# A change to a kernel

A Trainium2 kernel in raw Bass. Each change is traced through the code before it is run; then its result is given, and at the end why.

## The kernel

This version passes the check below. Parts that the changes do not touch are left out, as marked.

~~~python
import concourse.bass as bass
from concourse import mybir
from contextlib import ExitStack
import numpy as np
F32 = mybir.dt.float32
BF16 = mybir.dt.bfloat16
U32 = mybir.dt.uint32
ACT = mybir.ActivationFunctionType
ALU = mybir.AluOpType
AX = mybir.AxisListType.X
BATCH, SEQ, DIM = 32, 64, 256
TOKENS = BATCH * SEQ
P = 128
TILES = TOKENS // P
TG = 4
GROUPS = TILES // TG
GTOK = TG * P
# ... lines 18 to 22 left out
NGRP, TOPG, TOP0 = 4, 2, 4
E1, I1, TOP1 = 8, 1024, 2
# ... lines 25 to 46 left out
class Count:
    primed, base = False, 0
    def __init__(self, es, nc, name, per=1, step=1):
        self.sem, self.per, self.step = es.enter_context(nc.semaphore(name)), per, step
# ... lines 51 to 53 left out
class Banks:
# ... lines 55 to 63 left out
    def done(self, i):
        engine = self.uses[i][1]
# ... lines 66 to 76 left out
PAIRS = TILES // 2
PTOK = 2 * P
RG = 4
def pair_tiles(p):
    return slice(2 * p, 2 * p + 2)
def row_scores(nc, S, still, moving, pair_in_group):
    for t in range(2):
        for m in range(KC):
            for r in range(RG):
                rows = slice(32 * r, 32 * r + 32)
# ... lines 87 to 92 left out
def layer0(nc, es, io, fx):
    PJ, SB, OB = fx.PJ, fx.SB, fx.OB
    X, XTA = fx.X, fx.XT
    ROUNDS = PAIRS + 2
# ... lines 97 to 100 left out
    fill = {(i, s): [] for i in range(-1, ROUNDS) for s in range(4)}
# ... lines 102 to 142 left out
    def sem(name):
        return es.enter_context(nc.semaphore("l0_" + name))
# ... lines 145 to 147 left out
    ld_x, ld_xt, ld_c = (count(n, step=16) for n in ("ld_x", "ld_xt", "ld_c"))
# ... lines 149 to 156 left out
    with ExitStack() as mem:
        def sb(name, shape):
            return mem.enter_context(nc.sbuf_tensor("l0_" + name, shape, F32))
# ... lines 160 to 174 left out
        W, WX, WT = sb("W", [P, RG, 4 * P]), sb("WX", [P, RG, 4 * P]), sb("WT", [P, RG, 4, P])
        O, OT, O2, OT2 = sb("O", [P, 2, DIM]), sb("OT", [P, KC, PTOK]), sb("O2", [P, 2, DIM]), sb("OT2", [P, KC, PTOK])
        XT = sb("XT", [P, KC, PTOK])
# ... lines 178 to 182 left out
        with nc.Block() as block:
            @block.sync
            def _(sp):
# ... lines 186 to 189 left out
                def load(g):
                    if g:
                        pj.wait_full(sp, ("la_v", g - 1, 1))
                    sp.dma_start(XTIN[:], io["xT"][:, g * GTOK:(g + 1) * GTOK].rearrange(
                        "(m p) t -> p m t", p=P)).then_inc(ld_xt.sem, 16)
                    if g:
                        pj.wait_full(sp, ("xa_v", g - 1, 1))
                    sp.dma_start(CT[:], io["cT"][:, g * GTOK:(g + 1) * GTOK].rearrange(
                        "(m p) t -> p m t", p=P)).then_inc(ld_c.sem, 16)
                    sp.dma_start(X[:, g * TG:(g + 1) * TG, :], io["x"][g * GTOK:(g + 1) * GTOK, :].rearrange(
                        "(t p) d -> p t d", p=P)).then_inc(ld_x.sem, 16)
# ... lines 201 to 215 left out
            def _(pool):
# ... lines 217 to 219 left out
                for b in range(2):
                    for a in range(2):
                        half = slice(a * SEQ, (a + 1) * SEQ)
# ... lines 223 to 225 left out
                own = fx.pool_steps
# ... lines 227 to 268 left out
            def _(act):
# ... lines 270 to 303 left out
                def exps(j, which):
                    act.wait_ge(q_root.sem, q_root.at(j))
                    for r in which:
                        act.wait_ge(xs_used.sem, xs_used.at(j, r))
                        for t in range(2):
                            part = WX[:, r, t * PTOK:(t + 1) * PTOK]
# ... lines 310 to 351 left out
            def _(dve):
                own = fx.dve_steps
# ... lines 354 to 374 left out
                def inputs(i, s):
                    for use in fill[i, s]:
# ... lines 377 to 388 left out
                        elif name == "la_v":
                            both = slice(2 * n, 2 * n + 2)
                            for s in range(PER):
                                half = slice(s * SEQ, (s + 1) * SEQ)
# ... lines 393 to 403 left out
                        else:
                            for a in range(2):
                                half = slice(a * SEQ, (a + 1) * SEQ)
# ... lines 407 to 412 left out
                def outputs(p, full, done, to, extra):
                    for t in range(2):
# ... lines 415 to 422 left out
                        nc.vector.tensor_tensor(to(t), got[:, :, :, 0:16],
                                                sums.unsqueeze(3).broadcast_to([P, 8, 2, 16]),
                                                ALU.mult).then_inc(done.sem, 1)
# ... lines 426 to 437 left out
                def apply(p, n, rooted, done):
                    dve.wait_ge(rooted.sem, rooted.at(p))
                    for t in range(2):
                        x = X[:, 2 * p + t, :]
                        nc.vector.tensor_scalar(x, x, mv[:, n, t, 0:1], rs[:, n, t:t + 1], ALU.subtract,
                                                ALU.mult).then_inc(done.sem, 1)
# ... lines 444 to 453 left out
                for i in range(ROUNDS):
# ... lines 455 to 478 left out
                    if la(i):
                        if i % 2 == 0:
                            dve.wait_ge(ld_x.sem, ld_x.at(i // 2))
# ... lines 482 to 498 left out
            def _(pe):
# ... lines 500 to 587 left out
                for i in range(ROUNDS):
# ... lines 589 to 598 left out
                    if xa(i):
# ... lines 600 to 605 left out
                        row_scores(nc, SB, lambda rows, m, t, s: QX[rows, m, t * P + s * SEQ:t * P + (s + 1) * SEQ],
                                   lambda rows, m, seq: KX[rows, gx % 2, m, seq], j % 2).then_inc(xs_full.sem, 1)
# ... lines 608 to 686 left out
class Route:
    def __init__(self, es, nc, mem, kept, x, e, k, groups, slot_tiles, steps):
# ... lines 689 to 694 left out
        self.slot = sb("slot", [P, TILES, e])
# ... lines 696 to 703 left out
        self.past, self.own, self.low, self.lim = (sb(n, [P, e]) for n in ("past", "own", "low", "lim"))
        self.need, self.key, self.exp, self.rank, self.after = (sb(n, [P, 1]) for n in
                                                                ("need", "key", "exp", "rank", "after"))
# ... lines 707 to 709 left out
        self.tslot, self.texp, self.tneed = (self.table[:, i, :] for i in range(3))
# ... lines 711 to 714 left out
        self.placed = sem("placed")
# ... lines 716 to 719 left out
    def on_pe(self, nc, pe, before, ones, rank_bank, total_bank):
# ... lines 721 to 724 left out
        nc.tensor.matmul(total_bank[:, 0:n], ones[:], flat, start=True, stop=True).then_inc(self.counted, 1)
# ... lines 726 to 733 left out
    def on_dve(self, nc, dve, logits, tri, last_first, thresholds, rank_bank, total_bank, meanwhile=None):
# ... lines 735 to 789 left out
        count, slots = self.upto[:, TILES - 1, :], dst[:, pad:]
# ... lines 791 to 810 left out
        v.tensor_copy(self.pos[:], self.posf[:]).then_inc(self.placed, 1)
    def order_on_dve(self, nc, dve, slot_no, ident, tile_row, key_bank, table_bank, fill=None, fills=((), ())):
# ... lines 813 to 843 left out
        for i in fills[1]:
            fill(i)
        dve.wait_ge(self.counted, 3)
        v.tensor_copy(self.table[:].rearrange("p i n -> p (i n)"), table_bank[:, 0:3 * n]).then_inc(self.placed, 1)
    def order_on_pe(self, nc, pe, ones, key_bank, table_bank, between=None):
        pe.wait_ge(self.steps.sem, self.key_step)
        nc.tensor.matmul(key_bank[:, 0:P], ones[:], self.diag[:], start=True, stop=True).then_inc(self.counted, 1)
        if between:
            between()
# ... lines 853 to 859 stand in the diff
        do(dve, v.tensor_tensor(c, self.upto, each(self.low[:]), ALU.is_gt))
        do(dve, v.tensor_tensor(c, c, each(self.own[:]), ALU.mult))
        do(dve, v.tensor_reduce(self.req[:], c, AX, ALU.add))
# ... lines 863 to 884 stand in the diff
                step(i * 4 + b, b, None)
        if visit:
            visit()
        done = at
    for j in range(n - PEEL, n):
        step(j, j % 4, n - 1 - j)
# ... lines 891 to 904 stand in the diff
    own(pool, nc.gpsimd.tensor_tensor(x, x, rows[:, 0], ALU.add))
    own(pool, nc.gpsimd.tensor_tensor(x, x, rows[:, 1], ALU.add))
def moe0(nc, es, io, fx):
    NT = fx.NS0
# ... lines 909 to 914 stand in the diff
        def sem(name):
            return es.enter_context(nc.semaphore("m0_" + name))
        r = Route(es, nc, mem, (fx.pos0, fx.wt0), "r0_", E0, TOP0, NGRP, NT, fx.dve_steps)
        W13 = sb("W13", [P, KC, E0, IW])
        W2A, W2B = sb("W2A", [P, E0, DIM]), sb("W2B", [P, E0, DIM])
        S13, S2 = sb("S13", [P, KC, 2, SC * P]), sb("S2", [P, SC, DIM])
        GS, US, HS_T = sb("GS", [P, 2, GTOK]), sb("US", [P, 2, GTOK]), sb("HS", [P, 2, SC, GTOK])
        Z = sb("Z", [P, TILES, DIM])
        XG, XGT = sb("XG", [P, 4, DIM]), sb("XGT", [P, 2, KC * P])
        SG, H, HT = sb("SG", [P, 2, I0]), sb("H", [P, 2, I0]), sb("HT", [P, 2, 2, P])
        Y = sb("Y", [P, 2, DIM])
        BT, BH, BU, BY = fx.PJ, fx.SB[0:2], fx.SB[2:4], fx.OB
        ld_sh, ld_w, padded = sem("ld_sh"), sem("ld_w"), sem("padded")
        sh_full, sh_used, sh_h = sem("sh_full"), sem("sh_used"), sem("sh_h")
        z_full, z_used = sem("z_full"), sem("z_used")
        sent, in_place, z_added = [sem(f"sent{b}") for b in range(2)], sem("in_place"), sem("z_added")
        slots, rows_out = (x.rearrange("(s p) d -> p s d", p=P) for x in (fx.xs, fx.ys))
        ld_x = [sem(f"ld_x{b}") for b in range(4)]
        t_full, t_used = sem("t_full"), sem("t_used")
# ... lines 934 to 937 left out
        due, gathered = sem("due"), [sem(f"gathered{b}") for b in range(2)]
        with nc.Block() as block:
            @block.sync
            def _(sp):
# ... lines 942 to 950 left out
                    sp.dma_start(S2[lo:lo + n, c, :], io["w2"][at:at + n, E0 + e, :]).then_inc(ld_sh, 16)
                for m in range(KC):
                    sp.dma_start(W13[:, m], io["w13"][m, :, 0:E0, :]).then_inc(ld_w, 16)
                sp.dma_start(W2A[:], io["w2"][0:P, 0:E0, :]).then_inc(ld_w, 16)
# ... lines 955 to 973 stand in the diff
            @block.gpsimd
            def _(pool):
                nc.gpsimd.memset(S13[:, :, :, HS:], 0.0)
                nc.gpsimd.memset(S2[:, SC - 1, :], 0.0).then_inc(padded, 1)
                nc.gpsimd.memset(HT[:], 0.0)
                nc.gpsimd.memset(W2B[:], 0.0).then_inc(padded, 1)
                for n in range(POOL_GATES):
                    g, c = divmod(n, SC)
# ... lines 982 to 984 left out
                    nc.gpsimd.tensor_tensor(HS_T[:, g % 2, c, :], GS[:, n % 2, :], US[:, n % 2, :],
                                            ALU.mult).then_inc(sh_h, 1)
                pool.wait_ge(fx.slots_zeroed, 32)
                pool.wait_ge(r.placed, 1)
# ... lines 989 to 1019 stand in the diff
                act.wait_ge(padded, 2)
                for g in range(GROUPS):
                    for c in range(SC):
                        n = SC * g + c
# ... lines 1024 to 1029 left out
                    for p in range(2 * (g - 1), 2 * g) if g else ():
                        act.wait_ge(z_full, p + 1)
                        nc.scalar.activation(Z[:, pair_tiles(p), :], BY[p % 2][:].rearrange("p (t d) -> p t d", t=2),
                                             ACT.Copy).then_inc(z_used, 1)
                for p in range(PAIRS - 2, PAIRS):
                    act.wait_ge(z_full, p + 1)
                    nc.scalar.activation(Z[:, pair_tiles(p), :], BY[p % 2][:].rearrange("p (t d) -> p t d", t=2),
                                         ACT.Copy).then_inc(z_used, 1)
                def rows(j, b):
                    act.wait_ge(t_full, j + 5)
                    nc.scalar.activation(XGT[:, b % 2, :], BT[b % 2][:, 0:KC * P], ACT.Copy).then_inc(t_used, 1)
                def silu(j, b):
                    act.wait_ge(u_full, j + 1)
                    nc.scalar.activation(SG[:, b % 2, :], BU[b % 2][:, 0:I0], ACT.Silu).then_inc(gate, 1)
# ... lines 1044 to 1047 left out
                def store(j, b):
                    s = act.value_load(r.tslot[0:1, bass.ds(j, 1)], min_val=0, max_val=NT - 1)
                    act.wait_ge(y_used, j + 1)
                    act.dma_start(rows_out[:, bass.ds(s, 1), :], Y[:, b % 2, :].unsqueeze(1)).then_inc(stored[b % 2], 16)
                def step(j, b, ahead):
                    if follows(ahead, 3):
                        rows(j + 3, b + 3)
                    if follows(ahead, 2):
                        silu(j + 2, b + 2)
# ... lines 1057 to 1066 stand in the diff
            @block.vector
            def _(dve):
                def slot_numbers():
                    r.steps(dve, nc.vector.tensor_reduce(fx.slot_no[:, 1:2], fx.before[:], AX, ALU.add))
                    r.steps(dve, nc.vector.tensor_scalar(fx.slot_no[:, 0:1], fx.slot_no[:, 1:2], -1.0, float(P - 1),
# ... lines 1072 to 1075 left out
                dve.wait_ge(sh_h, POOL_GATES)
                def gated(n):
                    g, c = divmod(n, SC)
                    dve.wait_ge(sh_used, 2 * n + 2)
                    dve.wait_ge(z_full, 2 * (g - 1))
                    nc.vector.tensor_tensor(HS_T[:, g % 2, c, :], GS[:, n % 2, :], US[:, n % 2, :],
# ... lines 1082 to 1090 stand in the diff
                                            ALU.mult).then_inc(h_done, 1)
                def step(j, b, ahead):
                    if follows(ahead, 2):
                        product(j + 2, b + 2)
                    dve.wait_ge(y_full, j + 1)
                    dve.wait_ge(stored[b % 2], 8 * (j + (2 - b % 2)))
                    nc.vector.tensor_copy(Y[:, b % 2, :], BY[b % 2][:, 0:DIM]).then_inc(y_used, 1)
                product(0, 0)
                product(1, 1)
                tile_pipeline(dve, step, NT)
            @block.tensor
            def _(pe):
                pe.sem_inc(t_full, 4)
                pe.wait_ge(ld_sh, 8 * 16)
                def shared_up(g, parts=range(SC)):
                    for c in parts:
                        n = SC * g + c
                        for i in range(2):
                            if n:
                                pe.wait_ge(sh_used, 2 * n - 1 + i)
                            product(nc, BT[i][:], [S13[:, m, i, c * P:(c + 1) * P] for m in range(KC)],
                                    [fx.XT[:, m, g * GTOK:(g + 1) * GTOK] for m in range(KC)]).then_inc(sh_full, 1)
                def shared_down(g):
                    pe.wait_ge(sh_h, SC * (g + 1))
                    for i in range(2):
                        p = 2 * g + i
                        if p >= 2:
                            pe.wait_ge(z_used, p - 1)
                        for t in range(2):
                            tok = slice((2 * i + t) * P, (2 * i + t + 1) * P)
                            last = product(nc, BY[p % 2][:, t * DIM:(t + 1) * DIM],
                                           [HS_T[:, g % 2, c, tok] for c in range(SC)], [S2[:, c, :] for c in range(SC)])
                        last.then_inc(z_full, 1)
                shared_up(0)
                shared_up(1)
                shared_down(0)
                r.on_pe(nc, pe, fx.before, fx.ones, BH[0], BH[1])
# ... lines 1128 to 1137 stand in the diff
                    pe.wait_ge(ld_x[b], 4 * (j - b) + 16)
                    for m in range(KC):
                        last = nc.tensor.transpose(BT[b % 2][:, m * P:(m + 1) * P], XG[:, b, m * P:(m + 1) * P],
                                                   fx.ident[:])
                    last.then_inc(t_full, 1)
                def gate_up(j, b):
                    e = expert(j)
                    pe.wait_ge(t_used, j + 1)
                    for m in range(KC):
                        last = nc.tensor.matmul(BU[b % 2][:, 0:IW], XGT[:, b % 2, m * P:(m + 1) * P],
                                                W13[:, m, bass.ds(e, 1), :], start=m == 0, stop=m == KC - 1)
                    last.then_inc(u_full, 1)
                def turn_product(j, b):
                    pe.wait_ge(h_done, j + 1)
                    nc.tensor.transpose(BH[b % 2][:, 0:P], H[:, b % 2, 0:P], fx.ident[:])
                    nc.tensor.transpose(BH[b % 2][0:KI, P:2 * P], H[:, b % 2, P:I0], fx.ident[:]).then_inc(ht_full, 1)
                def step(j, b, ahead):
                    if follows(ahead, 3):
                        rows(j + 3, (b + 3) % 4)
                    if follows(ahead, 2):
                        gate_up(j + 2, b + 2)
                    if follows(ahead, 1):
                        turn_product(j + 1, b + 1)
                    e = expert(j)
                    if not follows(ahead, 2):
                        pe.wait_ge(y_used, j - 1)
                    pe.wait_ge(ht_used, j + 1)
                    nc.tensor.matmul(BY[b % 2][:, 0:DIM], HT[:, b % 2, 0, :], W2A[:, bass.ds(e, 1), :],
                                     start=True, stop=False)
                    nc.tensor.matmul(BY[b % 2][:, 0:DIM], HT[:, b % 2, 1, :], W2B[:, bass.ds(e, 1), :],
                                     start=False, stop=True).then_inc(y_full, 1)
                pe.wait_ge(r.placed, 3)
                pe.wait_ge(ld_w, 64)
                pe.wait_ge(sh_used, 2 * SC * GROUPS)
                pe.wait_ge(z_used, PAIRS)
# ... lines 1173 to 1179 left out
def layer1(nc, es, io, fx):
    PJ, SB, OB, X = fx.PJ, fx.SB, fx.OB, fx.X
    ROUNDS = range(-1, PAIRS + 2)
# ... lines 1183 to 1202 left out
    def sem(name):
        return es.enter_context(nc.semaphore("l1_" + name))
# ... lines 1205 to 1207 left out
    gathered, combined = [sem(f"gathered{b}") for b in range(2)], sem("combined")
# ... lines 1209 to 1216 left out
    q_squared, h_gelu = count("q_squared"), sem("h_gelu")
    NLOADS = 8 * 16
    with ExitStack() as mem:
        def sb(name, shape, dt=F32):
            return mem.enter_context(nc.sbuf_tensor("l1_" + name, shape, dt))
# ... lines 1222 to 1227 left out
        XT, XTX, XTR = (sb(n, [P, KC, PTOK]) for n in ("XT", "XTX", "XTR"))
# ... lines 1229 to 1231 left out
        WX = sb("WX", [P, 2, RG, KC, 4, SEQ])
# ... lines 1233 to 1237 left out
        SS, R = sb("SS", [P, 2, 2, H32]), sb("R", [P, 2, 2, H32])
        HR = sb("HR", [P, TOKENS])
        mx, den, den2 = sb("mx", [P, RG, 8]), sb("den", [P, 2, H16]), sb("den2", [P, 2, H32])
        st, mv, rs = sb("st", [P, 3, 2, 6]), sb("mv", [P, 3, 2, 2]), sb("rs", [P, 3, 2])
        with nc.Block() as block:
# ... lines 1243 to 1247 left out
                sp.dma_start(rw2[:], io["rw2"]).then_inc(ld_n, 16)
                for m in range(KC):
                    sp.dma_start(CT[:, m, :], io["cT"][m * P:(m + 1) * P, :]).then_inc(ld_c, 16)
            @block.gpsimd
# ... lines 1252 to 1258 stand in the diff
                    pool.sem_inc(combined, 1)
                def norm_root(n, p):
                    pool.wait_ge(ln_stats[n].sem, ln_stats[n].at(p))
                    own(pool, nc.gpsimd.tensor_scalar(rs[:, n], mv[:, n, :, 1], EPS_LN, None, ALU.add))
# ... lines 1263 to 1268 left out
                for a in range(2):
                    half = slice(a * SEQ, (a + 1) * SEQ)
# ... lines 1271 to 1301 left out
            def _(act):
# ... lines 1303 to 1318 left out
                for i in ROUNDS:
# ... lines 1320 to 1366 left out
                    if has(i + 1):
                        use = ("sa_v", i + 1)
                        pj.wait_full(act, use)
                        for a in range(2):
                            half = slice(a * SEQ, (a + 1) * SEQ)
# ... lines 1372 to 1379 left out
                    if i == PAIRS + 1:
                        pj.wait_emptied(act, ("r1_h", PAIRS - 2))
                        for lo in range(0, (PAIRS - 1) * PTOK, GTOK):
                            part = HR[:, lo:min(lo + GTOK, (PAIRS - 1) * PTOK)]
                            last = nc.scalar.activation(part, part, ACT.Gelu)
                        last.then_inc(h_gelu, 1)
# ... lines 1386 to 1401 left out
                    if has(i):
                        use = ("xb_v", i)
                        pj.wait_full(act, use)
                        for a in range(2):
                            half = slice(a * SEQ, (a + 1) * SEQ)
# ... lines 1407 to 1416 left out
            def _(dve):
                own = fx.dve_steps
# ... lines 1419 to 1422 left out
                nc.vector.tensor_copy(one_hot[:], fx.ident[:]).then_inc(masked, 1)
                nc.vector.tensor_copy(past[:], fx.cneg[:]).then_inc(masked, 1)
                def whole(p):
                    if 2 * p + 1 >= EARLY:
                        dve.wait_ge(combined, 2 * p + 2 - EARLY)
# ... lines 1428 to 1448 left out
                def outputs(p, full, done, to, sums, h, d):
                    for t in range(2):
# ... lines 1451 to 1454 left out
                        nc.vector.tensor_tensor(to[:, t], got[:, :, :, 0:d],
                                                total.unsqueeze(3).broadcast_to([P, h // 2, 2, d]),
                                                ALU.mult).then_inc(done.sem, 1)
                own_order = O[:].rearrange("p t (n s d) -> p t n s d", s=2, d=D16)
                cross_order = O2[:].rearrange("p t (s n d) -> p t n s d", s=2, d=D32)
                def head_sums(n, squares, done):
                    nc.vector.tensor_reduce(SS[:, n].rearrange("p t h -> p (t h)"),
                                            squares[:].rearrange("p t (h d) -> p (t h) d", d=D32), AX,
                                            ALU.add).then_inc(done.sem, 1)
# ... lines 1464 to 1517 left out
                for n, lo, hi in ((0, 0, TILES - 2), (1, TILES - 2, TILES)):
                    use = ("r1_logit", n)
                    pj.wait_full(dve, use)
                    nc.vector.tensor_copy(fx.LG1[:, lo:hi, :], pj.bank(use)[:, 0:(hi - lo) * E1].rearrange(
                        "p (t e) -> p t e", e=E1)).then_inc(pj.emptied["D"], 1)
            @block.tensor
            def _(pe):
# ... lines 1525 to 1545 left out
                def cross_scores(j, t):
                    for m in range(KC):
                        for s in range(PER):
                            tok = slice(t * P + s * SEQ, t * P + (s + 1) * SEQ)
                            for r in range(RG):
                                rows = slice(32 * r, 32 * r + 32)
# ... lines 1552 to 1554 left out
                for i in ROUNDS:
                    j = i - 1
                    if has(i):
# ... lines 1558 to 1563 left out
                        for t in range(2):
                            for m in range(KC):
                                at = (2 * t + m) * P
                                for s in range(PER):
                                    tok = slice(t * P + s * SEQ, t * P + (s + 1) * SEQ)
                                    for r in range(RG):
                                        rows = slice(32 * r, 32 * r + 32)
# ... lines 1571 to 1644 left out
                    if i == PAIRS + 1:
                        use = ("r1_logit", 0)
                        pj.before_fill(pe, use)
                        pe.wait_ge(h_gelu, 1)
# ... lines 1649 to 1682 left out
                    if has(i):
                        pe.wait_ge(ln_done[1].sem, ln_done[1].at(i, 1))
                        turn_pair(("xb_xtr", i), X[:, pair_tiles(i), :])
# ... lines 1686 to 1689 left out
                pj.wait_emptied(pe, ("r1_h", PAIRS - 1))
                for t in range(2):
                    last = nc.tensor.matmul(pj.bank(use)[:, t * E1:(t + 1) * E1],
                                            HR[:, (TILES - 2 + t) * P:(TILES - 1 + t) * P], rw2[:], start=True, stop=True)
                last.then_inc(pj.full, 1)
# ... lines 1695 to 1702 stand in the diff
        def sem(name):
            return es.enter_context(nc.semaphore("m1_" + name))
        X = fx.X
        r = Route(es, nc, mem, (fx.pos1, fx.wt1), "r1_", E1, TOP1, 0, NS, fx.dve_steps)
        AC, ZB, ACT_T = sb("AC", [P, TILES, E2]), sb("ZB", [P, DIM]), sb("ACT_T", [P, GROUPS, GTOK])
        ZP = sb("ZP", [P, E1, DIM])
        w1, w2 = sb("w1", [P, WB, KC, I1]), sb("w2", [P, E1, CH, DIM])
        b1 = sb("b1", [P, WB, CH])
        b1T, b2 = sb("b1T", [P, E1, CH]), sb("b2", [P, DIM])
        g1T, eye = sb("g1T", [P, E1, CH]), sb("eye", [P, E1, E2])
        XG, XGT = sb("XG", [P, 4, DIM]), sb("XGT", [P, 2, KC * P])
        HT, Y = sb("HT", [P, 2, CH, P]), sb("Y", [P, 2, DIM])
        GA = sb("GA", [P, TILES, TOP1, DIM])
        used, term = sb("used", [P, TOP1, E1]), sb("term", [P, TILES, E1])
        st, mv, rs = sb("st", [P, TILES, 6]), sb("mv", [P, TILES, 2]), sb("rs", [P, TILES])
        BT, BU, BH, BY = fx.PJ, fx.SB[0:2], fx.SB[2:4], fx.OB
        slots, rows_out = (x.rearrange("(s p) d -> p s d", p=P) for x in (fx.xs1, fx.ys1))
        ld_s, g_full = sem("ld_s"), sem("g_full")
        ld_w1 = [sem(f"ld_w1_{b}") for b in range(WB)]
        ld_w2 = [sem(f"ld_w2_{i}") for i in range(E1 // 2)]
        sent, in_place = [sem(f"sent{b}") for b in range(LAG)], sem("in_place")
        ld_x = [sem(f"ld_x{b}") for b in range(4)]
        used_full, side_full, side_used = sem("used_full"), sem("side_full"), sem("side_used")
        t_full, t_used = sem("t_full"), sem("t_used")
        u_full, h_gelu = sem("u_full"), sem("h_gelu")
        y_full, y_used, finished = sem("y_full"), sem("y_used"), sem("finished")
        stored = [sem(f"stored{b}") for b in range(2)]
        due, gathered = sem("due"), [sem(f"gathered{i}") for i in range(AHEAD)]
# ... lines 1731 to 1735 left out
        with nc.Block() as block:
            @block.sync
            def _(sp):
                for b in range(2):
                    sp.sem_inc(stored[b], 16)
                sp.wait_ge(fx.slots_zeroed1, 32)
                for dst, src in ((b1T, io["b1T"]), (eye, io["eye"])):
                    sp.dma_start(dst[:], src).then_inc(ld_s, 16)
                sp.dma_start(b2[0:E2, :], io["b2"]).then_inc(ld_s, 16)
                for e in range(E1):
# ... lines 1746 to 1770 stand in the diff
                    sp.wait_ge(stored[(b + 1) % 2], 8 * j + (16 if b % 2 == 0 else 24))
# ... lines 1772 to 1778 stand in the diff
                for p in range(POOL_WRITES, PAIRS):
                    sp.wait_ge(normed, p + 1)
                    sp.dma_start(io["out"][2 * p * P:2 * (p + 1) * P, :].rearrange("(t p) d -> p t d", p=P),
                                 X[:, pair_tiles(p)]).then_inc(written_late, 16)
                sp.wait_ge(written, 16 * POOL_WRITES)
                sp.wait_ge(written_late, 16 * (PAIRS - POOL_WRITES))
            @block.gpsimd
            def _(pool):
                own = fx.pool_steps
                pool.wait_ge(fx.slots_zeroed1, 32)
                pool.wait_ge(r.placed, 1)
                def landed(t):
                    pool.wait_ge(sent[t % LAG], 16 * TOP1 * (t // LAG + 1))
                    pool.sem_inc(in_place, 1)
                for t in range(TILES):
                    for k in range(TOP1):
                        pool.indirect_dma_start(
                            out=fx.xs1, out_offset=bass.IndirectOffsetOnAxis(ap=r.pos[:, t, k:k + 1], axis=0),
                            in_=X[:, t, :], in_offset=None).then_inc(sent[t % LAG], 16)
# ... lines 1798 to 1801 left out
                def gather(p):
                    if p >= AHEAD:
                        pool.wait_ge(gathered[p % AHEAD], 32 * TOP1 * (p // AHEAD))
                    for t in range(2 * p, 2 * p + 2):
                        pool.wait_ge(finished, pool.value_load(r.ready[0:1, t:t + 1], min_val=2, max_val=NS + 1))
                        pool.sem_inc(due, 1)
                        for k in range(TOP1):
                            pool.indirect_dma_start(
                                out=GA[:, t, k, :], out_offset=None, in_=fx.ys1,
                                in_offset=bass.IndirectOffsetOnAxis(ap=fx.pos1[:, t, k:k + 1], axis=0),
                            ).then_inc(gathered[p % AHEAD], 16)
# ... lines 1813 to 1817 left out
                def write(p):
                    pool.wait_ge(normed, p + 1)
                    pool.dma_start(io["out"][2 * p * P:2 * (p + 1) * P, :].rearrange("(t p) d -> p t d", p=P),
                                   X[:, pair_tiles(p)]).then_inc(written, 16)
                pool.wait_ge(r.placed, 3)
# ... lines 1823 to 1830 left out
            def _(act):
                r.on_act(nc, act)
                act.wait_ge(ld_s, 48)
                nc.scalar.activation(g1T[:], b1T[:], ACT.Gelu).then_inc(g_full, 1)
                def rows(j, b):
                    act.wait_ge(t_full, j + 5)
                    nc.scalar.activation(XGT[:, b % 2, :], BT[b % 2][:, 0:KC * P], ACT.Copy).then_inc(t_used, 1)
                def gelu(j, b):
                    for i in range(2):
                        act.wait_ge(u_full, 2 * j + i + 1)
                        for c in range(HC):
                            at = i * HC + c
                            last = nc.scalar.activation(HT[:, b % 2, at, :], BU[i][:, c * P:(c + 1) * P], ACT.Gelu,
                                                        bias=b1[:, b % WB, at:at + 1])
                        last.then_inc(h_gelu, 1)
                def step(j, b, ahead):
                    if follows(ahead, 2):
                        rows(j + 2, b)
                    if follows(ahead, 1):
                        gelu(j + 1, b + 1)
# ... lines 1851 to 1858 stand in the diff
            def _(dve):
                r.on_dve(nc, dve, fx.LG1[:], fx.tri[:], fx.last_first[:, 0:E1], fx.thresholds[:], BH[0], BH[1])
                r.order_on_dve(nc, dve, fx.slot_no[:], fx.ident[:], fx.tile_row[:], BT[0], BT[1])
                r.ready_on_dve(nc, dve, fx.ident[:], BU[0], BU[1], 1)
                do = r.steps
                dve.wait_ge(used_full, 1)
                do(dve, nc.vector.tensor_reduce(
                    used[:], BY[0][:, 0:TOP1 * TILES * E1].rearrange("p (k t e) -> p k e t", k=TOP1, t=TILES), AX,
# ... lines 1867 to 1884 left out
                for i in range(E1 // 2):
                    dve.wait_ge(ld_w2[i], 32)
# ... lines 1887 to 1901 left out
                dve.wait_ge(in_place, TILES)
                for p in range(PAIRS):
                    dve.wait_ge(side_full, GROUPS + p + 2)
                    nc.vector.tensor_tensor(X[:, pair_tiles(p)], side(("rest", p))[:].rearrange("p (t d) -> p t d", t=2),
                                            X[:, pair_tiles(p)], ALU.add).then_inc(side_used, 1)
# ... lines 1907 to 1913 left out
                for p in range(PAIRS):
                    dve.wait_ge(gathered[p % AHEAD], 32 * TOP1 * (p // AHEAD + 1))
# ... lines 1916 to 1931 left out
            def _(pe):
                pe.sem_inc(t_full, 4)
                pe.sem_inc(h_gelu, 2)
# ... lines 1935 to 1967 left out
                def rows(j, b):
                    pe.wait_ge(ld_x[b], 4 * (j - b) + 16)
                    for m in range(KC):
                        last = nc.tensor.transpose(BT[b % 2][:, m * P:(m + 1) * P],
                                                   XG[:, b, m * P:(m + 1) * P], fx.ident[:])
                    last.then_inc(t_full, 1)
                def up(j, b):
                    pe.wait_ge(t_used, j + 1)
                    pe.wait_ge(ld_w1[b], 8 * (j - b) + 32)
                    for i in range(2):
                        pe.wait_ge(h_gelu, 2 * j + i + 1)
# ... lines 1979 to 1985 left out
                def step(j, b, ahead):
                    if follows(ahead, 2):
                        rows(j + 2, (b + 2) % 4)
                    if follows(ahead, 1):
                        up(j + 1, (b + 1) % 4)
                    e = expert(j)
                    for i in range(2):
                        pe.wait_ge(h_gelu, 2 * j + i + 3)
                        for c in range(i * HC, (i + 1) * HC):
                            last = nc.tensor.matmul(BY[b % 2][:, 0:DIM], HT[:, b % 2, c, :],
                                                    w2[:, bass.ds(e, 1), c, :], start=c == 0, stop=c == CH - 1)
                    last.then_inc(y_full, 1)
                pe.wait_ge(r.placed, 2)
                rows(0, 0)
                rows(1, 1)
# ... lines 2001 to 2006 stand in the diff
    pass
def decoder(nc, io):
    es = ExitStack()
    with es:
        fx = Fixed()
        def sb(name, shape):
            return es.enter_context(nc.sbuf_tensor(name, shape, F32))
        banks = [es.enter_context(nc.psum_tensor(f"bank{i}", [P, 512], F32)) for i in range(8)]
        fx.PJ, fx.SB, fx.OB = banks[0:2], banks[2:6], banks[6:8]
        fx.ident, fx.ones = sb("ident", [P, P]), sb("ones", [P, P])
        fx.cmask = sb("cmask", [P, SEQ])
        fx.cneg = sb("cneg", [P, SEQ])
        fx.hm16 = sb("hm16", [P, 8])
        fx.hm8 = sb("hm8", [P, 16])
        fx.neghalf, fx.epsln, fx.epsrms = sb("neghalf", [P, 1]), sb("epsln", [P, 1]), sb("epsrms", [P, 1])
        fx.NS0 = (TOKENS * TOP0 + E0 * (P - 1)) // P
        fx.NS1 = (TOKENS * TOP1 + E1 * (P - 1)) // P
        rows = fx.NS0 * P
        fx.xs, fx.ys = (nc.dram_tensor(n, (rows, DIM), F32).ap() for n in ("xs", "ys"))
        fx.xs1, fx.ys1 = (nc.dram_tensor(n, (rows, DIM), F32).ap() for n, rows in
                          (("xs1", fx.NS1 * P), ("ys1", fx.NS1 * P)))
        fx.tri = sb("tri", [P, NGRP, NGRP])
        fx.last_first = sb("last_first", [P, E0])
        fx.before = sb("before", [P, P])
        fx.thresholds = sb("thresholds", [P, TILES])
        fx.tile_row = sb("tile_row", list(io["tile_row"].shape))
        fx.slot_no = sb("slot_no", [P, 2])
        fx.zeros = sb("zeros", [P, DIM])
        fx.dve_steps, fx.pool_steps = (Steps(es.enter_context(nc.semaphore(n))) for n in ("dve_steps", "pool_steps"))
        fx.slots_zeroed = es.enter_context(nc.semaphore("slots_zeroed"))
        fx.slots_zeroed1 = es.enter_context(nc.semaphore("slots_zeroed1"))
        fx.LG, fx.LG1 = sb("LG", [P, TILES, E0]), sb("LG1", [P, TILES, E1])
        (fx.pos0, fx.wt0), (fx.pos1, fx.wt1) = (
            (es.enter_context(nc.sbuf_tensor(n + "pos", [P, TILES, k], U32)), sb(n + "wt", [P, TILES, k]))
            for n, k in (("r0_", TOP0), ("r1_", TOP1)))
        fx.ready = es.enter_context(nc.semaphore("constants"))
        fx.READY = 15 * 16
# ... lines 2044 to 2052 left out
        fx.X, fx.GA = sb("X", [P, TILES, DIM]), sb("GA", [P, 2, TOP0, DIM])
        with ExitStack() as turned:
            fx.XT = turned.enter_context(nc.sbuf_tensor("XT", [P, KC, TOKENS], F32))
# ... lines 2056 to 2059 left out
def layouts(a):
# ... lines 2061 to 2102 left out
    ar["b1"] = np.tile(a["L1_ffn_b1"][None], (P, 1, 1))
# ... lines 2104 to 2113 left out
    io = {}
    for name, v in arrays.items():
        io[name] = nc.dram_tensor("in_" + name, v.shape, mybir.dt.from_np(v.dtype), kind="ExternalInput").ap()
# ... lines 2117 to 2120 left out
~~~

## The check

Each version is built for the chip and then run in the instruction-level simulator with its race detector on. The run must end, and the outputs must be finite and agree with the reference within bounds. A version can fail by a data race, a semaphore race, a deadlock, NaN or inf, wrong values, a read of memory that it has not written, or a refusal by the build. The simulator fills memory that was never written with NaN and refuses most reads of bytes that still belong to an earlier tile. The race detector takes semaphore waits and drains, with what follows from them, as order. Queue order serves between TensorE's matmuls and transposes, except in the row-tile case below; on another engine it does not order a compute instruction's write after an earlier compute instruction's read, whatever the distance. It also counts as data races, when nothing orders them, two engines on one PSUM bank and 32-partition quadrant, reads included; two matmuls from different row tiles of one tiling mode into one bank and quadrant; and two Pool instructions in which different Q7 cores both read or both write the same 16 partitions, the cores being counted from each operand's start partition. A wait on an engine's compute instruction covers its earlier compute instructions. Most reads of SBUF or PSUM bytes last written under another tensor's name are refused, padding included.

## Change 1, to the kernel above

~~~diff
--- before.py
+++ after.py
@@ -853,7 +853,7 @@
         pe.wait_ge(self.steps.sem, self.table_step)
         nc.tensor.matmul(table_bank[:, 0:3 * self.slot_tiles], ones[:], self.vals[:].rearrange("p i n -> p (i n)"),
                          start=True, stop=True).then_inc(self.counted, 1)
-    def ready_on_dve(self, nc, dve, ident, req_bank, ready_bank, ahead):
+    def ready_on_dve(self, nc, dve, ident, req_bank, ready_bank, ahead, fill=None, fills=((), ())):
         do, e, v = self.steps, self.e, nc.vector
         each = lambda ap: ap.unsqueeze(1).broadcast_to([P, TILES, e])
         c = self.cmp[:, 0:TILES * e].rearrange("p (t e) -> p t e", e=e)
@@ -863,22 +863,27 @@
         do(dve, v.tensor_scalar(self.after[:], self.rank[:], 1.0 + ahead, None, ALU.add))
         do(dve, v.tensor_scalar(self.req[:], self.req[:], self.after[:, 0:1], None, ALU.mult))
         self.req_step = do.k
+        for i in fills[0]:
+            fill(i)
         dve.wait_ge(self.counted, 4)
         do(dve, v.tensor_reduce(self.last[0:TILES, :], req_bank[0:TILES, 0:P], AX, ALU.max))
         do(dve, v.tensor_scalar(self.diag[0:TILES, 0:TILES], ident[0:TILES, 0:TILES], self.last[0:TILES, 0:1], None,
                                 ALU.mult))
         self.ready_step = do.k
+        for i in fills[1]:
+            fill(i)
         dve.wait_ge(self.counted, 5)
         v.tensor_copy(self.ready[:], ready_bank[:, 0:TILES]).then_inc(self.placed, 1)
-    def ready_on_pe(self, nc, pe, ones, ident, req_bank, ready_bank):
+    def ready_on_pe(self, nc, pe, ones, ident, req_bank, ready_bank, between=None):
         pe.wait_ge(self.steps.sem, self.req_step)
         nc.tensor.transpose(req_bank[0:TILES, 0:P], self.req[:], ident[:]).then_inc(self.counted, 1)
+        if between:
+            between()
         pe.wait_ge(self.steps.sem, self.ready_step)
         nc.tensor.matmul(ready_bank[:, 0:TILES], ones[0:TILES, :], self.diag[0:TILES, 0:TILES],
                          start=True, stop=True).then_inc(self.counted, 1)
 PEEL = 7
-def tile_pipeline(engine, step, n, visits=()):
-    done = 0
+def tile_pipeline(engine, step, n, visits=(), done=0):
     for at, visit in (*visits, (n - PEEL, None)):
         with engine.Fori(done // 4, at // 4) as i:
             for b in range(4):
@@ -891,14 +896,18 @@
 def follows(ahead, k):
     return ahead is None or ahead >= k
 EARLY = 12
-def fetch_rows(nc, pool, fx, t, done):
+def fetch_row(pool, fx, t, k, done):
+    pool.indirect_dma_start(
+        out=fx.GA[:, t % 2, k, :], out_offset=None, in_=fx.ys,
+        in_offset=bass.IndirectOffsetOnAxis(ap=fx.pos0[:, t, k:k + 1], axis=0)).then_inc(done, 16)
+def fetch_rows(pool, fx, t, done):
     for k in range(TOP0):
-        pool.indirect_dma_start(
-            out=fx.GA[:, t % 2, k, :], out_offset=None, in_=fx.ys,
-            in_offset=bass.IndirectOffsetOnAxis(ap=fx.pos0[:, t, k:k + 1], axis=0)).then_inc(done, 16)
-def add_rows(nc, pool, fx, t, own):
+        fetch_row(pool, fx, t, k, done)
+def add_rows(nc, pool, fx, t, own, fetch=None):
     rows, x = fx.GA[:, t % 2], fx.X[:, t, :]
     for k in range(TOP0):
+        if fetch:
+            fetch(k)
         last = nc.gpsimd.tensor_scalar(rows[:, k], rows[:, k], fx.wt0[:, t, k:k + 1], 1.0, ALU.mult, ALU.mult)
     own(pool, last)
     own(pool, nc.gpsimd.tensor_tensor(rows[:, 0:2], rows[:, 0:2], rows[:, 2:4], ALU.add))
@@ -909,6 +918,7 @@
     IW, KI = 2 * I0, I0 - P
     HS, SC = SHARED * I0, 3
     POOL_GATES = 2 * SC + 1
+    FIRST, CHECKED = 7, 32
     with ExitStack() as mem:
         def sb(name, shape, dt=F32):
             return mem.enter_context(nc.sbuf_tensor("m0_" + name, shape, dt))
@@ -955,19 +965,24 @@
                 sp.wait_ge(padded, 2)
                 sp.dma_start(W2B[0:KI], io["w2"][P:I0, 0:E0, :]).then_inc(ld_w, 16)
                 sp.wait_ge(r.placed, 2)
-                def slot(j):
-                    return sp.value_load(r.tslot[0:1, bass.ds(j, 1)], min_val=0, max_val=NT - 1)
-                def load(j, b):
-                    need, s = sp.value_load(r.tneed[0:1, bass.ds(j, 1)], min_val=1, max_val=TILES), slot(j)
+                def load(j, b, checked=None):
+                    if checked is not None:
+                        need = sp.value_load(r.tneed[0:1, bass.ds(checked, 1)], min_val=1, max_val=TILES)
+                    s = sp.value_load(r.tslot[0:1, bass.ds(j, 1)], min_val=0, max_val=NT - 1)
                     sp.wait_ge(t_full, j + 1)
-                    sp.wait_ge(in_place, need)
+                    if checked is not None:
+                        sp.wait_ge(in_place, need)
                     sp.dma_start(XG[:, b, :].unsqueeze(1), slots[:, bass.ds(s, 1), :]).then_inc(ld_x[b], 16)
-                for j in range(7):
+                load(FIRST, FIRST % 4, FIRST)
+                with sp.Fori(0, CHECKED // 4) as i:
+                    for b in range(4):
+                        load(i * 4 + (FIRST + 1 + b), b, i * 4 + (FIRST + 4) if b == 0 else None)
+                sp.wait_ge(in_place, TILES)
+                with sp.Fori(0, (NT - FIRST - 1 - CHECKED) // 4) as i:
+                    for b in range(4):
+                        load(i * 4 + (FIRST + 1 + CHECKED + b), b)
+                for j in range(NT - (NT - FIRST - 1) % 4, NT):
                     load(j, j % 4)
-                def step(j, b, ahead):
-                    if follows(ahead, 7):
-                        load(j + 7, (b + 3) % 4)
-                tile_pipeline(sp, step, NT)
                 for b in range(2):
                     sp.wait_ge(stored[b], 16 + 16 * ((NT + 1 - b) // 2))
                 sp.sem_inc(y_used, 2)
@@ -989,31 +1004,38 @@
                 def landed(t):
                     pool.wait_ge(sent[t % 2], 16 * TOP0 * (t // 2 + 1))
                     pool.sem_inc(in_place, 1)
+                def add_shared(t, half):
+                    part = fx.X[:, t, half * P:(half + 1) * P]
+                    pool.wait_ge(z_used, t // 2 + 1)
+                    nc.gpsimd.tensor_tensor(part, part, Z[:, t, half * P:(half + 1) * P], ALU.add).then_inc(z_added, 1)
                 for t in range(TILES):
                     for k in range(TOP0):
                         pool.indirect_dma_start(
                             out=fx.xs, out_offset=bass.IndirectOffsetOnAxis(ap=r.pos[:, t, k:k + 1], axis=0),
                             in_=fx.X[:, t, :], in_offset=None).then_inc(sent[t % 2], 16)
-                    if t:
-                        landed(t - 1)
+                        if t and k == 1:
+                            landed(t - 1)
+                        if t and k % 2:
+                            add_shared(t - 1, k // 2)
                 landed(TILES - 1)
-                pool.wait_ge(z_used, PAIRS)
-                for p in range(PAIRS):
-                    nc.gpsimd.tensor_tensor(fx.X[:, pair_tiles(p), :], fx.X[:, pair_tiles(p), :], Z[:, pair_tiles(p), :],
-                                            ALU.add).then_inc(z_added, 1)
-                pool.wait_ge(z_added, PAIRS)
+                for half in range(2):
+                    add_shared(TILES - 1, half)
+                pool.wait_ge(z_added, 2 * TILES)
                 own = fx.pool_steps
-                def gather(t):
+                def may_fetch(t):
                     pool.wait_ge(y_used, pool.value_load(r.ready[0:1, t:t + 1], min_val=3, max_val=NT + 2))
                     pool.sem_inc(due, 1)
-                    fetch_rows(nc, pool, fx, t, gathered[t % 2])
+                def fetch(t, k):
+                    fetch_row(pool, fx, t, k, gathered[t % 2])
                 pool.wait_ge(r.placed, 3)
-                gather(0)
+                may_fetch(0)
+                for k in range(TOP0):
+                    fetch(0, k)
                 for t in range(EARLY):
                     if t + 1 < EARLY:
-                        gather(t + 1)
+                        may_fetch(t + 1)
                     pool.wait_ge(gathered[t % 2], 16 * TOP0 * (t // 2 + 1))
-                    add_rows(nc, pool, fx, t, own)
+                    add_rows(nc, pool, fx, t, own, (lambda k: fetch(t + 1, k)) if t + 1 < EARLY else None)
             @block.scalar
             def _(act):
                 r.on_act(nc, act)
@@ -1057,10 +1079,22 @@
                     if follows(ahead, 1):
                         turned_product(j + 1, b + 1)
                     store(j, b)
+                def load(j, b):
+                    need = act.value_load(r.tneed[0:1, j:j + 1], min_val=1, max_val=TILES)
+                    s = act.value_load(r.tslot[0:1, j:j + 1], min_val=0, max_val=NT - 1)
+                    act.wait_ge(t_full, j + 1)
+                    act.wait_ge(in_place, need)
+                    act.dma_start(XG[:, b, :].unsqueeze(1), slots[:, bass.ds(s, 1), :]).then_inc(ld_x[b], 16)
+                act.wait_ge(r.placed, 2)
+                for j in range(4):
+                    load(j, j)
                 rows(0, 0)
+                load(4, 0)
                 rows(1, 1)
+                load(5, 1)
                 silu(0, 0)
                 rows(2, 2)
+                load(6, 2)
                 silu(1, 1)
                 turned_product(0, 0)
                 tile_pipeline(act, step, NT)
@@ -1082,9 +1116,8 @@
                                             ALU.mult).then_inc(sh_h, 1)
                 r.order_on_dve(nc, dve, fx.slot_no[:], fx.ident[:], fx.tile_row[:], BU[0], BU[1], gated,
                                ((POOL_GATES, POOL_GATES + 1), (POOL_GATES + 2,)))
-                for n in range(POOL_GATES + 3, SC * GROUPS):
-                    gated(n)
-                r.ready_on_dve(nc, dve, fx.ident[:], BU[0], BU[1], 2)
+                r.ready_on_dve(nc, dve, fx.ident[:], BU[0], BU[1], 2, gated,
+                               ((POOL_GATES + 3,), (POOL_GATES + 4,)))
                 def product(j, b):
                     dve.wait_ge(gate, j + 1)
                     nc.vector.tensor_tensor(H[:, b % 2, :], BU[b % 2][:, I0:IW], SG[:, b % 2, :],
@@ -1128,10 +1161,10 @@
                 shared_up(2)
                 shared_down(1)
                 r.order_on_pe(nc, pe, fx.ones, BU[0], BU[1], lambda: shared_up(3, (0,)))
-                shared_up(3, (1, 2))
+                shared_up(3, (1,))
+                r.ready_on_pe(nc, pe, fx.ones, fx.ident, BU[0], BU[1], lambda: shared_up(3, (2,)))
                 shared_down(2)
                 shared_down(3)
-                r.ready_on_pe(nc, pe, fx.ones, fx.ident, BU[0], BU[1])
                 def expert(j):
                     return pe.value_load(r.texp[0:1, bass.ds(j, 1)], min_val=0, max_val=E0 - 1)
                 def rows(j, b):
@@ -1252,7 +1285,7 @@
             def _(pool):
                 own = fx.pool_steps
                 def fetch(t):
-                    fetch_rows(nc, pool, fx, t, gathered[t % 2])
+                    fetch_rows(pool, fx, t, gathered[t % 2])
                 def combine(t):
                     pool.wait_ge(gathered[t % 2], 16 * TOP0 * ((t - EARLY) // 2 + 1))
                     add_rows(nc, pool, fx, t, own)
@@ -1695,8 +1728,8 @@
 def moe1(nc, es, io, fx):
     NS, CH = fx.NS1, I1 // P
     E2 = 2 * E1
-    HC, WB = CH // 2, 4
-    AHEAD, LAG, POOL_WRITES = 2, 4, PAIRS - 2
+    HC, WB, CHECKED = CH // 2, 4, 12
+    AHEAD, LAG, POOL_WRITES = 2, 1, PAIRS - 2
     with ExitStack() as mem:
         def sb(name, shape):
             return mem.enter_context(nc.sbuf_tensor("m1_" + name, shape, F32))
@@ -1746,25 +1779,25 @@
                     sp.dma_start(w2[:, e], io["m1_w2"][:, e]).then_inc(ld_w2[e // 2], 16)
                 def slot(j):
                     return sp.value_load(r.tslot[0:1, bass.ds(j, 1)], min_val=0, max_val=NS - 1)
-                def load(j, b):
-                    need, s = sp.value_load(r.tneed[0:1, bass.ds(j, 1)], min_val=1, max_val=TILES), slot(j)
+                def load(j, b, checked):
+                    if checked:
+                        need = sp.value_load(r.tneed[0:1, bass.ds(j, 1)], min_val=1, max_val=TILES)
+                    s = slot(j)
                     sp.wait_ge(t_full, j + 1)
-                    sp.wait_ge(in_place, need)
+                    if checked:
+                        sp.wait_ge(in_place, need)
                     sp.dma_start(XG[:, b, :].unsqueeze(1), slots[:, bass.ds(s, 1), :]).then_inc(ld_x[b], 16)
-                def load_w1(j, b, freed=None):
+                def load_w1(j, b, freed):
                     e = sp.value_load(r.texp[0:1, bass.ds(j, 1)], min_val=0, max_val=E1 - 1)
-                    if freed is not None:
-                        sp.wait_ge(h_gelu, freed)
+                    sp.wait_ge(h_gelu, freed)
                     sp.dma_start(w1[:, b].unsqueeze(2), io["m1_w1"][:, :, bass.ds(e, 1), :]).then_inc(ld_w1[b], 16)
                     sp.dma_start(b1[:, b].unsqueeze(1), io["b1T"][:, bass.ds(e, 1), :]).then_inc(ld_w1[b], 16)
                 sp.wait_ge(r.placed, 2)
-                for j in range(WB):
-                    load_w1(j, j)
-                    for i in ((0, 1), (2, 3), (), (4, 5))[j]:
-                        load(i, i % 4)
-                def step(j, b, ahead):
+                for j in (4, 5):
+                    load(j, j % 4, True)
+                def step(j, b, ahead, checked=False):
                     if follows(ahead, 6):
-                        load(j + 6, (b + 2) % 4)
+                        load(j + 6, (b + 2) % 4, checked)
                     if follows(ahead, WB):
                         load_w1(j + WB, b, 2 * j + 4)
                     s = slot(j)
@@ -1772,7 +1805,11 @@
                     sp.sem_inc(finished, 1)
                     sp.wait_ge(y_used, j + 1)
                     sp.dma_start(rows_out[:, bass.ds(s, 1), :], Y[:, b % 2, :].unsqueeze(1)).then_inc(stored[b % 2], 16)
-                tile_pipeline(sp, step, NS)
+                with sp.Fori(0, CHECKED // 4) as i:
+                    for b in range(4):
+                        step(i * 4 + b, b, None, True)
+                sp.wait_ge(in_place, TILES)
+                tile_pipeline(sp, step, NS, done=CHECKED)
                 for b in range(2):
                     sp.wait_ge(stored[b], 16 + 16 * ((NS + 1 - b) // 2))
                 sp.sem_inc(finished, 1)
@@ -1851,8 +1888,23 @@
                     act.wait_ge(y_full, j + 1)
                     act.wait_ge(stored[b % 2], 8 * (j + (2 - b % 2)))
                     nc.scalar.activation(Y[:, b % 2, :], BY[b % 2][:, 0:DIM], ACT.Copy).then_inc(y_used, 1)
-                rows(0, 0)
-                rows(1, 1)
+                def load(j):
+                    need = act.value_load(r.tneed[0:1, j:j + 1], min_val=1, max_val=TILES)
+                    s = act.value_load(r.tslot[0:1, j:j + 1], min_val=0, max_val=NS - 1)
+                    act.wait_ge(in_place, need)
+                    act.dma_start(XG[:, j, :].unsqueeze(1), slots[:, bass.ds(s, 1), :]).then_inc(ld_x[j], 16)
+                def load_w1(j):
+                    e = act.value_load(r.texp[0:1, j:j + 1], min_val=0, max_val=E1 - 1)
+                    act.dma_start(w1[:, j].unsqueeze(2), io["m1_w1"][:, :, bass.ds(e, 1), :]).then_inc(ld_w1[j], 16)
+                    act.dma_start(b1[:, j].unsqueeze(1), io["b1T"][:, bass.ds(e, 1), :]).then_inc(ld_w1[j], 16)
+                act.wait_ge(r.placed, 2)
+                for j in range(2):
+                    load_w1(j)
+                for j in range(4):
+                    load(j)
+                for j in range(2):
+                    rows(j, j)
+                    load_w1(2 + j)
                 gelu(0, 0)
                 tile_pipeline(act, step, NS)
             @block.vector
@@ -2001,6 +2053,8 @@
                 pe.wait_ge(r.placed, 3)
                 up(0, 0)
                 pe.wait_ge(r.steps.sem, r.ac_step)
+                for i in range(E1 // 2):
+                    pe.wait_ge(ld_w2[i], 32)
                 tile_pipeline(pe, step, NS, ((8, sides(0, 2)), (12, sides(2, 4)), (16, sides(4, 6)), (20, sides(6, 8)),
                                              (24, sides(8, 10)), (28, sides(10, 13))))
 class Fixed:
~~~

### Trace

1. The diff, in order.
- `ready_on_dve` / `ready_on_pe`: optional `fill`, `fills`, `between`. `tile_pipeline`: a `done` start.
- `fetch_row` is split out, and `add_rows` takes `fetch` (GA, `gathered`).
- moe0 SP: loads from j=7, with the `in_place` check once per four, then once for all.
- moe0 Pool: landed and half-tile `add_shared` inside the scatter loop (X, Z, `z_added`); fetches interleaved with multiplies.
- moe0 Act: loads 0..6 (XG, `ld_x`). DVE/PE: gates 10 and 11 and `shared_up(3, (2,))` move into the ready exchange.
- moe1: LAG 4 to 1; loads 0..3 and w1 0..3 move to Act; SP checks `in_place` for 12 steps, then for all; PE waits on `ld_w2`.

2. Is there a cycle in the ready exchange? PE runs `shared_up(3, (1,))` (n=10), waits `req_step`, transposes into BU[0] (`counted` 4), runs n=11, waits `ready_step`, then issues the matmul (`counted` 5). DVE records `req_step`, then runs gated(10), which needs `sh_used` 22 and `z_full` 4. PE issued n=10 before its `req_step` wait, and `shared_down(1)` earlier still. DVE then waits `counted` 4, which PE posts before n=11. gated(11) comes after `ready_step`; it needs `sh_used` 24, from n=11, which precedes PE's wait on `ready_step`. Act reaches n=9, 10, 11 before its group-3 Z copies, since the `for p` loop stands beside `for c`, not inside it. No cycle is visible.

3. Which banks are used there? `shared_up` fills BT (PJ); the exchange uses BU (SB[2:4]); `shared_down` uses BY (OB). They are disjoint. BU[1] still held the order table, which DVE copied before the instruction behind `ready_step`, and a wait on an instruction covers earlier ones. HS: gated(10) and gated(11) write HS[1], last read by `shared_down(1)`, whose end is `z_full` 4, and `dve.wait_ge(z_full, 2 * (g - 1))` gives 4. Gate count: 7 by Pool, 7, 8, 9 in the order step, 10, 11 here, so 12 = SC*GROUPS.

4. moe0 load indices. E0 is not printed; with 16, NT = (8192+2032)//128 = 79. Act takes 0..6, SP 7. The first Fori has 8 trips: j = 8+4i+b, buffer b, equal to j%4; last trip 36..39. The second has (79-8-32)//4 = 9 trips: 40..75. The tail is range(79 - 71%4, 79) = 76, 77, 78. Each slot is loaded once. Another NT changes the tail by the same arithmetic.

5. `ld_x[b]` now has two issuers: can a PE wait be met by the wrong DMA? PE `rows(3)` waits `ld_x[3]` 16 and `rows(7)` waits 32. SP's load(7) waits `t_full` 8; with the priming of 4, that is `rows(3)` finished, so both its wait and its read of XG[3] are past. Act's load(4) waits `t_full` 5, after rows(0). SP load(8) waits 9, after rows(4), hence after Act's load(4) landed. At most one DMA is in flight per semaphore, as the Trainium skill's DMA page asks.

6. Does the check once per four cover its neighbours? For b=0 the index is `i * 4 + (FIRST + 4)` = 11, 15, ..., 39, which is the last j of each group. This covers 8..10 if `tneed` does not fall along the order. The ranking lines (813 to 843) are left out; the names `need`, `key`, `rank` suggest an order by need, and no printed line contradicts that. After j=39, `in_place` 16 covers everything. This remains an assumption.

7. Can Act stall the loads? Act waits `placed` 2, then `in_place`. Pool's scatter now includes `add_shared`, which waits `z_used` t//2+1. Those Z copies all stand earlier in Act's program, and need PE `shared_down(3)`, DVE gates and Pool gates, none of which waits on `in_place`. Act load(4..6) follow rows(0..2), whose `t_full` waits already reach 5..7. PE rows(0..2) need only loads 0..2. The chain drains.

8. Pool scatter, t=1: k=0 and k=1 issued; landed(0) waits `sent[0]` 64, then half 0 of X[0] is added; k=3 adds half 1. Tile 0's scatters have landed, so rewriting X[0] harms no reader. `sent[0]` is not incremented again before t=2. At t=15 landed(14) waits `sent[0]` 64*8 = 512, which is 8 even tiles of 4 scatters. After the loop landed(15), then two halves; `z_added` totals 2*15+2 = 32 = 2*TILES. Z pair t//2 is present at `z_used` t//2+1.

9. Fetch interleave, t=0: `may_fetch(1)`, wait `gathered[0]` 64, then fetch(1,k) into GA[1] between multiplies on GA[0]. At t=1 the fetch for tile 2 rewrites GA[0], read by `add_rows` of tile 0, whose closing `own` calls come earlier, as they did for the old, earlier fetch. Parity keeps waits and increments on different semaphores. At t=11 no fetch is passed. The lambda is called within its own trip. The remaining printed `fetch_rows` caller, in layer1, drops `nc` with the definition.

10. moe1 Pool, LAG 1: landed(t) waits `sent[0]` 32(t+1). The four lines after the scatter (1798 to 1801) are left out. If they waited on tile t-LAG after issuing tile t, both would share one semaphore slot even at LAG 4, a race the passing kernel would already have. A ring of LAG semaphores is clean with lag LAG-1, which at 1 is landed(t) immediately. The printed form supports this without proving it.

11. moe1 loads. NS = (4096+1016)//128 = 39. Act loads 0..3 into fresh XG buffers; `slots_zeroed1` is covered through Pool's wait before its `in_place` increments. SP load(4), load(5) wait `t_full` 5 and 6, which rows(0) and rows(1) post. SP steps 0..11 load 6..17 checked; then `in_place` 16; then `tile_pipeline` Fori(3, 8), steps 12..31, and the tail 32..38. Nothing is skipped.

12. w1: Act issues two DMAs per `ld_w1[j]`, 32 in all; up(j) waits 8*(j-b)+32. SP's `load_w1(4, 0, 4)` waits `h_gelu` 4: primed 2 plus both halves of tile 0, so up(0) and its bias read are over. Act issues w1 2 and 3 before gelu(0), and PE needs only w1 0 for that gelu.

13. New PE waits `ld_w2[i]` 32: two 16-increments per pair of experts, issued by SP before it waits `placed` 2. SP cannot be blocked on PE at that point. The new `value_load`s on Act read the table after `placed` 2, which DVE posts from the copy.

14. Weighing: no printed line gives a race, cycle or lost load. The riskiest new access is SP's unchecked xs reads at j=8+4i+1..3, ordered by the group's `in_place` wait on its last member's need; it rests on unprinted sorting. Next is LAG 1 through unprinted lines. The forecast is a pass.

Verdict before the run: it passes the check (chance of passing: 82 in 100).

### Result

The version passed the check. It also gave the right result on a Trainium2 chip.

## Why change 1 passed

A near version failed with a data race:

~~~text
RaceCondition: Single-core race (core 0)
READ(m1_w2) without proper synchronization with prior op WRITE(m1_w2) that updates m1_ld_w2_1 to 16, but this READ only waited on m1_ld_w2_1 >= 0. The prior op is SDMA packets on HWDGE queue of SP (qSPDynamicHW) engines 0,1,2,3,4,5,6,7,8,9,10,11,12,13,14,15 (#132 on engine 0).
Prior Instruction I-10036 :  SP DMACopy out=[dt.float32@m1_w2_set+4096:[[16384, 128], [1, 2048]]] in=[dt.float32@in_m1_w2_set+4096:[[16384, 128], [1, 2048]]] queue=qSPDynamicHW mode=Copy oob_is_err=True cce_op=AluOpType.bypass single_packet=False ant_dge_precooked=True  update:S[m1_ld_w2_1]+=16
[cut]
~~~

From that version to this one:

~~~diff
--- before.py
+++ after.py
@@ -2054,4 +2054,6 @@
                 up(0, 0)
                 pe.wait_ge(r.steps.sem, r.ac_step)
+                for i in range(E1 // 2):
+                    pe.wait_ge(ld_w2[i], 32)
                 tile_pipeline(pe, step, NS, ((8, sides(0, 2)), (12, sides(2, 4)), (16, sides(4, 6)), (20, sides(6, 8)),
                                              (24, sides(8, 10)), (28, sides(10, 13))))
~~~

The easiest place to break is PE's read of `w2[:, bass.ds(e, 1), c, :]` in moe1's `step`. `e` is a runtime value, so any expert may be read. SP loads w2 with two increments of 16 per `ld_w2[e // 2]`. The added loop over `range(E1 // 2)`, with `pe.wait_ge(ld_w2[i], 32)`, stands before `tile_pipeline(pe, step, NS, ...)` and covers every pair.

The near version lacks only that loop. Its message names a READ of m1_w2 that waited on `m1_ld_w2_1 >= 0`, against the SP copy at offset 4096. One expert is CH*DIM = 8*256 = 2048 elements, so that copy is expert 2, pair 1. The reader's instruction is cut; it is likely PE's matmul, since the differing lines are PE's.

The base kernel had no such printed PE wait. There SP issued the w1 and row loads after w2 on its own queue. The Trainium skill's DMA page says a semaphore increment lands only after every earlier write from that SDMA engine. PE's waits on those later SP loads therefore likely covered w2. This change moves the first loads to Act, which has its own rings on the SDMA engines, so waits on those loads do not show that SP's w2 copies have landed. The deciding rule is the skill's: a reader needs the full completion count of the DMA that wrote its bytes, or something that follows it.

The trace in hindsight. Step 13 decided it, but only partly: it checked that the new `ld_w2` wait of 32 is reachable, not that PE's w2 reads need it once the first loads leave SP's queue. Step 14 named the unchecked xs reads as riskiest and passed over w2.

Step 4 guessed E0 as 16. Step 6 assumed loads ordered by need (lines left out), and step 10 guessed the role of lines after the scatter with LAG 1. The pass shows no fault from these on the inputs run; it does not print those lines.

To carry over. When a kernel's first loads move to another DMA queue, check which earlier loads on the old queue a consumer was covering only through waits on those loads, and whether it now waits on their own semaphores for the full count.
